# A change to a kernel

A Trainium2 kernel in raw Bass. Each change is traced through the code before it is run; then its result is given, and at the end why.

## The inputs

The reference program's inputs, by name, type and shape:

~~~text
x: float32 [2048, 256]
adj: float32 [2048, 2048]
L0_gnn_W_neigh: float32 [256, 256]
L0_gnn_b_neigh: float32 [256]
L0_gnn_W_self: float32 [256, 256]
L0_gnn_b_self: float32 [256]
L0_ffn_Wg: float32 [256, 8]
L0_ffn_bg: float32 [8]
L0_ffn_W1: float32 [8, 256, 1024]
L0_ffn_b1: float32 [8, 1024]
L0_ffn_W2: float32 [8, 1024, 256]
L0_ffn_b2: float32 [8, 256]
~~~

## The kernel

This version passes the check below. Parts that the changes do not touch are left out, as marked.

~~~python
from contextlib import ExitStack
import concourse.bass as bass
from concourse import mybir
F32 = mybir.dt.float32
F32R = mybir.dt.float32r
BF16 = mybir.dt.bfloat16
I32 = mybir.dt.int32
U32 = mybir.dt.uint32
ALU = mybir.AluOpType
ACT = mybir.ActivationFunctionType
AX = mybir.AxisListType
Rows = bass.IndirectOffsetOnAxis
P = 128
EPS = 1e-5
TOPK = 2
SLOT = 2 * P
NOWHERE = 1 << 20
def gnn_moe_kernel(nc, x, adj_t, wn_t, ws_t, b_neigh, b_self, wg, bg, w12, b1_t, b2, out):
    N, D = x.shape
    E, F = b1_t.shape[0], b1_t.shape[1] * b1_t.shape[2]
    T = N // P
    DC = D // P
    FC = F // P
    G1 = D + 2
    HALF = N // 2
    WW = DC * F + FC * D
    WCH = WW // 4
    SLOTS = (TOPK * N + E * SLOT - 1) // SLOT
    NS = SLOTS + 1
    PAIR_ROWS = E * N + SLOT
    assert T % 2 == 0 and SLOTS % 2 == 1 and DC == 2 and FC % 2 == 0 and WCH == F
    z_rows = nc.dram_tensor("z_rows", (N, D), F32, kind="Internal").ap()
    pairs = nc.dram_tensor("pairs", (PAIR_ROWS, 4), F32, kind="Internal").ap()
    with ExitStack() as ctx:
        def sb(name, shape, dt=F32):
            return ctx.enter_context(nc.sbuf_tensor(name, shape, dt))
        def sem(name):
            return ctx.enter_context(nc.semaphore(name))
        def sems(name, n=2):
            return [sem(f"{name}{j}") for j in range(n)]
# ... lines 41 to 79 left out
        tri = sb("tri", [1, E, E])
        iota_s = sb("iota_s", [1, NS])
        tb8 = sb("tb8", [1, 2, E, E])
        cnt = sb("cnt", [1, 3, E])
        ge = sb("ge", [1, 2, NS, E])
        tab_f = sb("tab_f", [1, 4, NS])
        tab = sb("tab", [1, 2, NS], I32)
        w_raw = sb("w_raw", [P, 2, WW])
        b1_sb = sb("b1_sb", [P, 2, FC])
        b2_sb = sb("b2_sb", [P, 2, D])
        slot_pair = sb("slot_pair", [P, 2, 2, 4])
        kept = sb("kept", [P, 2, 2], I32)
        zg = sb("zg", [P, 2, 2, D])
        h_raw = sb("h_raw", [P, 2, 2 * SLOT])
        h_hi = sb("h_hi", [P, FC, SLOT], F32R)
        h_lo = sb("h_lo", [P, FC, SLOT], F32R)
        ex = sb("ex", [P, 2, 2])
        den = sb("den", [P, 2])
# ... lines 98 to 102 left out
        def adj_split(b, part):
            at = T * (G1 + D) + (2 * b + part) * N
            return split[:, at:at + N]
        def w_split(b, part):
            return split[:, (2 * b + part) * WW:(2 * b + part + 1) * WW]
# ... lines 108 to 110 left out
        bank = [ctx.enter_context(nc.psum_tensor(f"bank{j}", [P, 512], F32)) for j in range(8)]
# ... lines 112 to 135 left out
        table_ready = sem("table_ready")
        w_in, b_in, pair_in = sems("w_in"), sems("b_in"), sems("pair_in")
        w_hi_ready, w_lo_ready = sem("w_hi_ready"), sem("w_lo_ready")
        z_got = [sems(f"z_got{b}_") for b in range(2)]
        zt_ps, zt_hi_ready, zt_lo_ready = sem("zt_ps"), sem("zt_hi_ready"), sem("zt_lo_ready")
        hid_ps, hid_relu, hid_hi, hid_lo = sem("hid_ps"), sem("hid_relu"), sem("hid_hi"), sem("hid_lo")
        ex_ready, coef_step = sem("ex_ready"), sem("coef_step")
        y_ps, y_biased, y_ready = sem("y_ps"), sem("y_biased"), sem("y_ready")
        y_added = sems("y_added")
        idx_kept = sem("idx_kept")
        passed = {e: sem(f"passed_{e}") for e in ("sp", "pool", "dve")}
        NQ = FC // 2
        RELUS = [2 + 6 * (q // 2) + 4 * (q % 2) for q in range(NQ)]
        CHOICE = 4
        LN2 = 8
        def settle(eng, name):
            eng.sem_inc(passed[name], 1)
        with nc.Block() as block:
            @block.sync
            def _(sp):
                x_v = x.rearrange("(t p) d -> p t d", p=P)
                for j in range(4):
                    sp.dma_start(x_sb[:, 4 * j:4 * j + 4, :], x_v[:, 4 * j:4 * j + 4, :]).then_inc(x_in[j], 16)
                sp.dma_start(gw_raw[:, :, 0:D], wn_t.rearrange("(c p) f -> p c f", p=P)).then_inc(gw_in, 16)
                sp.dma_start(gw_raw[:, :, D:2 * D], ws_t.rearrange("(c p) f -> p c f", p=P)).then_inc(gw_in, 16)
                sp.dma_start(bias_n[:], b_neigh[None, :].to_broadcast([P, D])).then_inc(bias_in, 16)
                sp.dma_start(bias_s[:], b_self[None, :].to_broadcast([P, D])).then_inc(bias_in, 16)
                sp.dma_start(wg_sb[:], wg.rearrange("(c p) e -> p c e", p=P)).then_inc(bias_in, 16)
                sp.dma_start(bg_sb[:], bg[None, :].to_broadcast([P, E])).then_inc(bias_in, 16)
                for b in range(2):
                    sp.dma_start(adj_raw[:, b, :], adj_t[b]).then_inc(adj_in[b], 16)
                sp.wait_ge(fill_ready, 2)
                sp.dma_start(pairs.rearrange("(p r) w -> p r w", p=P), fill[:]).then_inc(fill_out, 16)
                sp.dma_start(w_raw[:, 0, :], w12[0]).then_inc(w_in[0], 16)
                sp.dma_start(b1_sb[:, 0, :], b1_t[0]).then_inc(b_in[0], 16)
                sp.dma_start(b2_sb[:, 0, :], b2[0:1, :].to_broadcast([P, D])).then_inc(b_in[0], 16)
                for b in range(2):
                    sp.wait_ge(adj_lo, 2 * b + 2)
                    sp.dma_start(adj_raw[:, b, :], adj_t[2 + b]).then_inc(adj_in[b], 16)
                def store(i, b):
                    sp.wait_ge(z_ready, i + 1)
                    sp.dma_start(out[bass.ds(i * P, P), :], x1[:, b, :]).then_inc(x1_out[b], 16)
                    sp.dma_start(z_rows[bass.ds(i * P, P), :], z[:, b, :]).then_inc(z_out[b], 16)
# ... lines 179 to 183 left out
                for i in range(T - 4, T):
                    store(i, i % 2)
                def load_pairs(b, at):
                    rows = pairs[bass.ds(at, SLOT), :].rearrange("(j p) w -> p j w", p=P)
                    sp.dma_start(slot_pair[:, b, :, :], rows).then_inc(pair_in[b], 16)
                def first_row(s):
                    return sp.value_load(tab[0:1, 1, bass.ds(s, 1)], min_val=0, max_val=E * N)
                def expert(s):
                    return sp.value_load(tab[0:1, 0, bass.ds(s, 1)], min_val=0, max_val=E - 1)
                def load_weights(b, e):
                    sp.dma_start(w_raw[:, b, :], w12[bass.ds(e, 1)].rearrange("a p n -> (a p) n")).then_inc(w_in[b], 16)
                def hold(s, value):
                    sp.wait_ge(s, value)
                    settle(sp, "sp")
                def ahead(s, b, two=True):
                    if two:
                        hold(w_lo_ready, 4 * s + 4)
                        load_weights(b, expert(s + 2))
                        hold(zt_ps, s + 1)
                        hold(idx_kept, s + 1)
                        hold(ex_ready, s + 1)
                        load_pairs(b, first_row(s + 2))
                    if not isinstance(s, int) or s >= 1:
                        hold(y_biased, s)
                    e = expert(s + 1)
                    sp.dma_start(b1_sb[:, 1 - b, :], b1_t[bass.ds(e, 1)].rearrange("a p n -> (a p) n")).then_inc(b_in[1 - b], 16)
                    sp.dma_start(b2_sb[:, 1 - b, :], b2[bass.ds(e, 1), :].to_broadcast([P, D])).then_inc(b_in[1 - b], 16)
                for b in range(2):
                    for c in range(TOPK):
                        sp.wait_ge(pair_out[b][c], 16 * T // 2)
                load_pairs(0, 0)
                sp.wait_ge(table_ready, 1)
                load_pairs(1, first_row(1))
                load_weights(1, expert(1))
                for s in range(2):
                    ahead(s, s)
                with sp.Fori(1, (SLOTS - 3) // 2) as k:
                    for b in range(2):
                        ahead(2 * k + b, b)
                ahead(SLOTS - 3, 0)
                ahead(SLOTS - 2, 1, two=False)
                for j in range(2):
                    sp.wait_ge(y_added[j], 16 * SLOTS)
                    sp.wait_ge(x1_out[j], 16 * T // 2)
            @block.gpsimd
            def _(pool):
                pool.memset(ones[:], 1.0).then_inc(ones_ready, 1)
                pool.memset(ident[:], 0.0).then_inc(fill_ready, 1)
                pool.memset(upper[:], 1.0)
                pool.memset(fill[:], 0.0)
                pool.memset(pair[:], 0.0)
                pool.memset(zg[:], 0.0)
                pool.memset(tri[:], 1.0)
                pool.memset(g_hi[:, :, D:D + 1].bitcast(F32), 1.0)
                pool.memset(g_hi[:, :, D + 1:D + 2].bitcast(F32), 0.0)
                pool.iota(thr[:], [[SLOT, 8]], base=0, channel_multiplier=0, allow_small_or_imprecise_dtypes=True)
                pool.iota(iota_s[:], [[1, NS]], base=0, channel_multiplier=0, allow_small_or_imprecise_dtypes=True)
                pool.iota(iota_e[:], [[1, E]], base=0, channel_multiplier=0, allow_small_or_imprecise_dtypes=True)
                pool.iota(base0[:], [[N, E]], base=0, channel_multiplier=0, allow_small_or_imprecise_dtypes=True)
                pool.iota(first_rows[:], [[N // P, E]], base=0, channel_multiplier=0, allow_small_or_imprecise_dtypes=True)
                pool.memset(others[:], 1.0)
                pool.memset(eps[:], EPS)
                pool.iota(tokens[:], [[P, T]], base=0, channel_multiplier=1).then_inc(consts, 1)
                pool.wait_ge(consts, 1)
                pool.memset(fill[:, :, 0:1].bitcast(I32), NOWHERE).then_inc(fill_ready, 1)
                pool.affine_select(ident[:], ident[:], [[-1, P]], ALU.not_equal, 1.0, base=0, channel_multiplier=1)
                pool.affine_select(upper[:], upper[:], [[1, P]], ALU.is_gt, 0.0, base=0, channel_multiplier=-1)
# ... lines 251 to 254 left out
                def scatter(i, b, k):
# ... lines 256 to 260 left out
                    pool.tensor_tensor(pair[:, b, :, 1], top[:, b, 1:2].to_broadcast([P, TOPK]), t0.to_broadcast([P, TOPK]), ALU.subtract)
                    pool.tensor_tensor(pair[:, b, :, 2], top[:, b, 0:TOPK], t0.to_broadcast([P, TOPK]), ALU.subtract).then_inc(pair_ready, 1)
                    pool.wait_ge(pair_ready, i + 1)
                    pool.wait_ge(slot_ready, i + 1)
                    settle(pool, "pool")
                    for c in range(TOPK):
                        pool.indirect_dma_start(pairs, Rows(slot_i[:, b, c:c + 1], 0), pair[:, b, c, :],
                                                None).then_inc(pair_out[b][c], 16)
                with pool.Fori(0, T // 2) as k:
                    for b in range(2):
                        scatter(2 * k + b, b, k)
                for b in range(2):
                    pool.wait_ge(z_out[b], 16 * T // 2)
                    pool.wait_ge(x1_out[b], 16 * T // 2)
                def gather(s, b, k):
                    pool.wait_ge(pair_in[b], 16 * k + 16)
                    if not isinstance(s, int) or s >= 2:
                        pool.wait_ge(zt_ps, s - 1)
                    settle(pool, "pool")
                    for j in range(2):
                        pool.indirect_dma_start(zg[:, b, j, :], None, z_rows, Rows(slot_pair[:, b, j, 0:1].bitcast(I32), 0),
                                                bounds_check=N - 1, oob_is_err=False).then_inc(z_got[b][j], 16)
                def add(s, b):
                    pool.wait_ge(y_ready, 2 * s + 2)
                    settle(pool, "pool")
                    for j in range(2):
                        pool.indirect_dma_start(out, Rows(kept[:, b, j:j + 1], 0), y_c[:, b, j, :], None,
                                                bounds_check=N - 1, oob_is_err=False,
                                                compute_op=ALU.add).then_inc(y_added[j], 16)
                    for j in range(2):
                        pool.wait_ge(y_added[j], 16 * s + 16)
                    settle(pool, "pool")
                def keep(b):
                    pool.tensor_copy(kept[:, b, :, None], slot_pair[:, b, :, 0:1].bitcast(I32)).then_inc(idx_kept, 1)
                for b in range(2):
                    gather(b, b, 0)
                    keep(b)
                def turn(s, b, k, more=True):
                    if more:
                        gather(s + 2, b, k + 1)
                    pool.wait_ge(idx_kept, s + 1)
                    add(s, b)
                    if more:
                        keep(b)
                with pool.Fori(0, (SLOTS - 3) // 2) as k:
                    for b in range(2):
                        turn(2 * k + b, b, k)
                turn(SLOTS - 3, 0, (SLOTS - 3) // 2)
                turn(SLOTS - 2, 1, 0, more=False)
                turn(SLOTS - 1, 0, 0, more=False)
            @block.scalar
            def _(act):
                act.wait_ge(ones_ready, 1)
                act.activation(warm[:, 0:1], ones[:, 0:1], ACT.Sqrt)
                act.wait_ge(gw_in, 32)
                act.activation(gw_hi[:], gw_raw[:], ACT.Copy).then_inc(gw_split, 1)
                act.wait_ge(var_all, 1)
                act.activation(ln[:, 1, :], ln[:, 0, :], ACT.Sqrt).then_inc(std_all, 1)
                def rows_high(i, b):
                    act.wait_ge(ht_ps, i + 1)
                    act.activation(zt[:, 2 * D * b:2 * D * b + D], bank[b][:, 0:D], ACT.Copy).then_inc(ht_hi, 1)
                def features_high(i, b):
                    act.wait_ge(gs_ps, i + 1)
                    act.activation(g_hi[:, bass.ds(i, 1), 0:D], bank[2 + b][:, None, 0:D], ACT.Copy).then_inc(g_hi_ready, 1)
                rows_high(0, 0)
                with act.Fori(0, T // 2 - 1) as k:
# ... lines 327 to 332 left out
                def high(i, b, half, k):
                    act.wait_ge(adj_in[b], 16 * k + 16)
                    cols = slice(half * HALF, half * HALF + HALF)
                    act.activation(adj_split(b, 0)[:, cols], adj_raw[:, b, cols], ACT.Copy).then_inc(adj_hi, 1)
                def root(i):
                    act.wait_ge(var_ready, i + 1)
                    act.activation(sm[:, 4:5], mv[:, 0, 1:2], ACT.Sqrt, bias=eps[:]).then_inc(std_ready, 1)
                def logits_in(i):
                    act.wait_ge(zt_r_ps, i + 1)
                    act.activation(ztf[:], bank[6][:, 0:D], ACT.Copy).then_inc(zt_r_sb, 1)
# ... lines 343 to 364 left out
                act.activation(warm[:, 1:2], ones[:, 0:1], ACT.Exp)
                def high_w(b, c, k):
                    act.wait_ge(w_in[b], 16 * k + 16)
                    cols = slice(c * WCH, c * WCH + WCH)
                    act.activation(w_split(b, 0)[:, cols], w_raw[:, b, cols], ACT.Copy).then_inc(w_hi_ready, 1)
                def high_z(s):
                    act.wait_ge(zt_ps, s + 1)
                    act.activation(zt[:, 0:2 * D], bank[6][:], ACT.Copy).then_inc(zt_hi_ready, 1)
                def slot(s, b, k, more=True):
                    act.wait_ge(pair_in[b], 16 * k + 16)
                    if not isinstance(s, int) or s >= 1:
                        act.wait_ge(coef_step, 3 * s)
                    act.activation(ex[:], slot_pair[:, b, :, 1:3], ACT.Exp).then_inc(ex_ready, 1)
                    act.wait_ge(b_in[b], 32 * k + 32)
                    if more:
                        act.wait_ge(y_ps, s)
                    for q in range(NQ):
                        act.wait_ge(hid_ps, NQ * s + q + 1)
                        if not isinstance(s, int) or s > 0 or q >= 2:
                            act.wait_ge(hid_lo, NQ * s + q - 1)
                        for c in range(2):
                            act.activation(h_raw[:, q % 2, c * SLOT:c * SLOT + SLOT], bank[2 + q][:, c * SLOT:c * SLOT + SLOT],
                                           ACT.Relu, bias=b1_sb[:, b, 2 * q + c:2 * q + c + 1]).then_inc(hid_relu, 1)
                            if q % 2:
                                act.activation(h_hi[:, 2 * q + c, :], bank[2 + q][:, c * SLOT:c * SLOT + SLOT],
                                               ACT.Relu, bias=b1_sb[:, b, 2 * q + c:2 * q + c + 1]).then_inc(hid_relu, 1)
                        if q == 0 and (not isinstance(s, int) or s >= 1):
                            results(s - 1, 1 - b)
                    if more:
                        high_w(1 - b, 0, k + b)
                        high_w(1 - b, 1, k + b)
                        high_z(s + 1)
                        high_w(1 - b, 2, k + b)
                        high_w(1 - b, 3, k + b)
                def results(s, b):
                    act.wait_ge(y_biased, s + 1)
                    act.wait_ge(coef_step, 3 * s + 3)
                    if not isinstance(s, int) or s >= 2:
                        act.wait_ge(y_added[0], 16 * s - 16)
                        act.wait_ge(y_added[1], 16 * s - 16)
                    for j in range(2):
                        act.activation(y_c[:, b, j, :], y_b[:, j * D:j * D + D], ACT.Copy,
                                       scale=coef[:, b, j:j + 1]).then_inc(y_ready, 1)
                act.wait_ge(acc_done, T)
                for c in range(4):
                    high_w(0, c, 0)
                high_z(0)
                for s in range(2):
                    slot(s, s, 0)
                with act.Fori(1, SLOTS // 2) as k:
                    for b in range(2):
                        slot(2 * k + b, b, k)
                slot(SLOTS - 1, 0, SLOTS // 2, more=False)
                results(SLOTS - 1, 0)
            @block.vector
            def _(dve):
                own = [0]
                def link(ins):
                    own[0] += 1
                    ins.then_inc(dve_own, 1)
                    dve.wait_ge(dve_own, own[0])
# ... lines 426 to 432 left out
                link(last)
                dve.tensor_scalar(ln[:, 0, :], mv[:, :, 1], EPS, None, ALU.add).then_inc(var_all, 1)
                dve.wait_ge(std_all, 1)
                link(dve.reciprocal(ln[:, 1, :], ln[:, 1, :]))
# ... lines 437 to 440 left out
                def normed(i, b):
                    dve.tensor_scalar(hn[:, b, None, :], x_sb[:, bass.ds(i, 1), :], mv[:, bass.ds(i, 1), 0], ln[:, 3, bass.ds(i, 1)],
                                      ALU.subtract, ALU.mult).then_inc(hn_ready, 1)
# ... lines 444 to 448 left out
                link(dve.tensor_tensor(bias[:], bias_n[:], bias_s[:], ALU.add))
                def rows_low(i, b, more=True):
                    dve.wait_ge(ht_hi, i + 1)
                    dve.tensor_tensor(zt[:, 2 * D * b + D:2 * D * b + 2 * D], bank[b][:, 0:D], zt[:, 2 * D * b:2 * D * b + D],
                                      ALU.subtract).then_inc(ht_lo, 1)
                    if more:
                        normed(i + 2, b)
                def features(i, b):
                    dve.wait_ge(g_hi_ready, i + 1)
                    dve.tensor_tensor(g_lo[:, bass.ds(i, 1), :], bank[2 + b][:, None, 0:D], g_hi[:, bass.ds(i, 1), 0:D],
                                      ALU.subtract)
                    dve.tensor_tensor(self_sb[:, bass.ds(i, 1), :], bank[2 + b][:, None, D:2 * D], bias[:, None, :],
                                      ALU.add).then_inc(g_done, 1)
                rows_low(0, 0)
                with dve.Fori(0, T // 2 - 2) as k:
# ... lines 464 to 470 left out
                def low(i, b, half, k):
                    dve.wait_ge(adj_hi, 2 * i + half + 1)
                    cols = slice(half * HALF, half * HALF + HALF)
                    dve.tensor_tensor(adj_split(b, 1)[:, cols], adj_raw[:, b, cols], adj_split(b, 0)[:, cols],
                                      ALU.subtract).then_inc(adj_lo, 1)
# ... lines 476 to 481 left out
                def pick(i, b, step):
                    if step > 0:
                        dve.wait_ge(route, CHOICE * i + step)
                    if step == 0:
                        dve.wait_ge(logit_ps, i + 1)
                        dve.tensor_tensor(lg[:], bank[7][:, 0:E], bg_sb[:], ALU.add).then_inc(route, 1)
                    if step == 1:
                        if not isinstance(i, int) or i >= 2:
# ... lines 490 to 495 left out
                    if step == 3:
                        dve.tensor_tensor(hot[:], iota_e[:, None, :].to_broadcast([P, TOPK, E]),
                                          top_i[:, 0:TOPK, None].to_broadcast([P, TOPK, E]), ALU.is_equal).then_inc(route, 1)
                    if step == 4:
                        dve.tensor_tensor(mask[:, b, :], hot[:, 0, :], hot[:, 1, :], ALU.add).then_inc(mask_ready, 1)
                def place(i, b, k, step):
                    if step == 0:
                        dve.wait_ge(rank_ps, i + 1)
                        dve.tensor_tensor(hot_pos[:], hot[:], bank[5][:, None, 0:E].to_broadcast([P, TOPK, E]),
                                          ALU.mult).then_inc(hot_used, 1)
                    if step == 1:
                        if not isinstance(i, int) or i >= 2:
                            for c in range(TOPK):
                                dve.wait_ge(pair_out[b][c], 16 * k)
                        dve.wait_ge(hot_used, i + 1)
                        with nc.allow_low_precision(reason="row numbers, exact in float32 and as integers"):
                            dve.tensor_reduce(slot_i[:, b, :], hot_pos[:], AX.X, ALU.add).then_inc(slot_ready, 1)
                def turn(i, b, k, choose=True, placed=True, lows=True):
                    def after(n, plain=False):
                        dve.wait_ge(dve_own, LN2 * i + first + n)
                        if plain:
                            settle(dve, "dve")
                    dve.wait_ge(acc_done, i + 1)
                    dve.tensor_scalar(sm[:, 0:1], bank[b][:, D:D + 1], EPS, None, ALU.add).then_inc(dve_own, 1)
                    if placed:
                        place(i - 3, 1 - b, k + b - 2, 0)
                    after(1)
                    dve.reciprocal(sm[:, 1:2], sm[:, 0:1]).then_inc(dve_own, 1)
                    if choose:
                        pick(i - 2, b, 0)
                    after(2)
                    dve.scalar_tensor_tensor(out=xt[:, None, :], in0=bank[b][:, None, 0:D], scalar=sm[:, 1:2],
                                             in1=self_sb[:, bass.ds(i, 1), :], op0=ALU.mult, op1=ALU.add).then_inc(acc_read, 1)
                    if placed:
                        place(i - 3, 1 - b, k + b - 2, 1)
                    if choose:
                        pick(i - 2, b, 1)
                    dve.wait_ge(acc_read, i + 1)
                    dve.wait_ge(x1_out[b], 16 * k)
                    dve.wait_ge(z_out[b], 16 * k)
                    dve.scalar_tensor_tensor(out=x1[:, b, None, :], in0=xt[:, None, :], scalar=0.0, in1=x_sb[:, bass.ds(i, 1), :],
                                             op0=ALU.max, op1=ALU.add).then_inc(dve_own, 1)
                    if choose:
                        pick(i - 2, b, 2)
                    if lows:
                        low(i + 2, b, 0, k + 1)
                    after(3)
                    dve.bn_stats(stats[:, 0, :], x1[:, b, :]).then_inc(dve_own, 1)
                    if choose:
                        pick(i - 2, b, 3)
                    after(4, plain=True)
                    dve.bn_aggr(mv[:, 0, :], stats[:, 0, :]).then_inc(var_ready, 1)
                    if choose:
                        pick(i - 2, b, 4)
                    if lows:
                        low(i + 2, b, 1, k + 1)
                    dve.wait_ge(std_ready, i + 1)
                    dve.reciprocal(sm[:, 5:6], sm[:, 4:5]).then_inc(dve_own, 1)
                    after(5)
                    dve.scalar_tensor_tensor(out=sm[:, 6:7], in0=sm[:, 5:6], scalar=-0.5, in1=sm[:, 5:6],
                                             op0=ALU.mult, op1=ALU.mult).then_inc(dve_own, 1)
                    after(6)
                    dve.scalar_tensor_tensor(out=sm[:, 7:8], in0=mv[:, 0, 1:2], scalar=EPS, in1=sm[:, 6:7],
                                             op0=ALU.add, op1=ALU.mult).then_inc(dve_own, 1)
                    after(7)
                    dve.scalar_tensor_tensor(out=sm[:, 8:9], in0=sm[:, 7:8], scalar=1.5, in1=sm[:, 5:6],
                                             op0=ALU.add, op1=ALU.mult).then_inc(dve_own, 1)
                    after(8)
                    dve.tensor_scalar(z[:, b, :], x1[:, b, :], mv[:, 0, 0:1], sm[:, 8:9], ALU.subtract,
                                      ALU.mult).then_inc(z_ready, 1)
# ... lines 566 to 579 left out
                def tlink(ins):
                    tn[0] += 1
                    ins.then_inc(table_own, 1)
                    dve.wait_ge(table_own, tn[0])
                r0 = slice(0, 1)
                dve.wait_ge(rank_ps, T + 1)
                tlink(dve.tensor_tensor(cnt[:, 0, :], bank[5][r0, 0:E], base0[r0, :], ALU.subtract))
                tlink(dve.tensor_tensor(tb8[:, 0], cnt[:, 0, :, None].to_broadcast([1, E, E]), thr[:, None, :].to_broadcast([1, E, 8]), ALU.is_gt))
                tlink(dve.tensor_reduce(cnt[:, 1, :], tb8[:, 0], AX.X, ALU.add))
                tlink(dve.tensor_tensor(tb8[:, 1], tri[:], cnt[:, 1, None, :].to_broadcast([1, E, E]), ALU.mult))
                tlink(dve.tensor_reduce(cnt[:, 2, :], tb8[:, 1], AX.X, ALU.add))
                tlink(dve.tensor_tensor(ge[:, 0], iota_s[:, :, None].to_broadcast([1, NS, E]), cnt[:, 2, None, :].to_broadcast([1, NS, E]), ALU.is_ge))
                dve.tensor_reduce(tab_f[:, 0, :], ge[:, 0], AX.X, ALU.add)
                tlink(dve.tensor_tensor(ge[:, 1], ge[:, 0], cnt[:, 1, None, :].to_broadcast([1, NS, E]), ALU.mult))
                tlink(dve.tensor_reduce(tab_f[:, 1, :], ge[:, 1], AX.X, ALU.add))
                tlink(dve.tensor_tensor(tab_f[:, 2, :], iota_s[:], tab_f[:, 1, :], ALU.subtract))
                tlink(dve.tensor_scalar(tab_f[:, 2, :], tab_f[:, 2, :], float(SLOT), None, ALU.mult))
                tlink(dve.scalar_tensor_tensor(out=tab_f[:, 3, :], in0=tab_f[:, 0, :], scalar=float(N), in1=tab_f[:, 2, :],
                                               op0=ALU.mult, op1=ALU.add))
                dve.tensor_scalar(tab[:, 0, :], tab_f[:, 0, :], float(E - 1), None, ALU.min)
                dve.tensor_scalar(tab[:, 1, :], tab_f[:, 3, :], float(E * N), None, ALU.min).then_inc(table_ready, 1)
                def low_w(b, c, s):
                    dve.wait_ge(w_hi_ready, 4 * s + c + 1)
                    cols = slice(c * WCH, c * WCH + WCH)
                    dve.tensor_tensor(w_split(b, 1)[:, cols], w_raw[:, b, cols], w_split(b, 0)[:, cols],
                                      ALU.subtract).then_inc(w_lo_ready, 1)
                def low_z(s):
                    dve.wait_ge(zt_hi_ready, s + 1)
                    dve.tensor_tensor(zt[:, 2 * D:4 * D], bank[6][:], zt[:, 0:2 * D], ALU.subtract).then_inc(zt_lo_ready, 1)
                def slot(s, b, k, more=True):
                    dve.wait_ge(ex_ready, s + 1)
                    if not isinstance(s, int) or s >= 2:
                        dve.wait_ge(y_ready, 2 * s - 2)
                    dve.tensor_scalar(den[:], ex[:, :, 0], 1.0, None, ALU.add).then_inc(coef_step, 1)
                    dve.wait_ge(coef_step, 3 * s + 1)
                    dve.reciprocal(den[:], den[:]).then_inc(coef_step, 1)
                    dve.wait_ge(coef_step, 3 * s + 2)
                    dve.tensor_tensor(coef[:, b, :], den[:], ex[:, :, 1], ALU.mult).then_inc(coef_step, 1)
                    for q in range(NQ):
                        dve.wait_ge(hid_relu, RELUS[-1] * s + RELUS[q])
                        raw = h_raw[:, q % 2, :]
                        hi = h_hi[:, 2 * q:2 * q + 2, :].rearrange("p a t -> p (a t)")
                        if q % 2 == 0:
                            dve.tensor_copy(hi, raw).then_inc(hid_hi, 1)
                            dve.wait_ge(hid_hi, NQ // 2 * s + q // 2 + 1)
                        dve.tensor_tensor(h_lo[:, 2 * q:2 * q + 2, :].rearrange("p a t -> p (a t)"), raw, hi,
                                          ALU.subtract).then_inc(hid_lo, 1)
                    if more:
                        low_w(1 - b, 0, s + 1)
                        low_w(1 - b, 1, s + 1)
                        low_z(s + 1)
                        low_w(1 - b, 2, s + 1)
                        low_w(1 - b, 3, s + 1)
                    dve.wait_ge(y_ps, s + 1)
                    if not isinstance(s, int) or s >= 1:
                        dve.wait_ge(y_ready, 2 * s)
                    dve.tensor_tensor(y_b[:].rearrange("p (j d) -> p j d", j=2), bank[b][:].rearrange("p (j d) -> p j d", j=2),
                                      b2_sb[:, b, None, :].to_broadcast([P, 2, D]), ALU.add).then_inc(y_biased, 1)
                for c in range(4):
                    low_w(0, c, 0)
                low_z(0)
                for s in range(2):
                    slot(s, s, 0)
                with dve.Fori(1, SLOTS // 2) as k:
                    for b in range(2):
                        slot(2 * k + b, b, k)
                slot(SLOTS - 1, 0, SLOTS // 2, more=False)
            @block.tensor
            def _(pe):
                pe.wait_ge(consts, 2)
                def rows_t(i, b):
                    pe.wait_ge(hn_ready, i + 1)
                    if not isinstance(i, int) or i >= 2:
                        pe.wait_ge(ht_lo, i - 1)
                    for c in range(DC):
                        last = pe.transpose(bank[b][:, c * P:c * P + P], hn[:, b, c * P:c * P + P], ident[:])
                    last.then_inc(ht_ps, 1)
                def products(out_ap, terms):
                    for n, (o, w, m) in enumerate(terms):
                        last = pe.matmul(o, w, m, start=(n == 0), stop=(n == len(terms) - 1), skip_group_check=True)
                    return last
                def features(i, b):
                    pe.wait_ge(ht_lo, i + 1)
                    if not isinstance(i, int) or i >= 2:
                        pe.wait_ge(g_done, i - 1)
                    hi, lo = zt[:, 2 * D * b:2 * D * b + D], zt[:, 2 * D * b + D:2 * D * b + 2 * D]
                    terms = []
                    for c in range(DC):
                        cc = slice(c * P, c * P + P)
                        terms += [(bank[2 + b][:], hi[:, cc], gw_hi[:, c, :]), (bank[2 + b][:], hi[:, cc], gw_lo[:, c, :]),
                                  (bank[2 + b][:], lo[:, cc], gw_hi[:, c, :])]
                    products(None, terms).then_inc(gs_ps, 1)
                pe.wait_ge(gw_split, 2)
                rows_t(0, 0)
# ... lines 674 to 683 left out
                def aggregate(b, j0, j1):
                    hi, lo = adj_split(b, 0), adj_split(b, 1)
                    for j in range(j0, j1):
                        jj = slice(j * P, j * P + P)
                        pe.matmul(bank[b][:, 0:G1], hi[:, jj], g_hi[:, j, :], start=(j == 0), stop=False, skip_group_check=True)
                        pe.matmul(bank[b][:, 0:D], hi[:, jj], g_lo[:, j, :], start=False, stop=False, skip_group_check=True)
                        last = pe.matmul(bank[b][:, 0:G1], lo[:, jj], g_hi[:, j, :], start=False, stop=(j == T - 1),
                                         skip_group_check=True)
                    return last
                def transpose_z(i, b):
                    pe.wait_ge(z_ready, i + 1)
                    if not isinstance(i, int) or i >= 1:
                        pe.wait_ge(zt_r_sb, i)
                    for c in range(DC):
                        last = pe.transpose(bank[6][:, c * P:c * P + P], z[:, b, c * P:c * P + P], ident[:])
                    last.then_inc(zt_r_ps, 1)
                def logits(i):
                    pe.wait_ge(zt_r_sb, i + 1)
                    if not isinstance(i, int) or i >= 1:
                        pe.wait_ge(route, CHOICE * i - CHOICE + 1)
                    for c in range(DC):
                        last = pe.matmul(bank[7][:, 0:E], ztf[:, c * P:c * P + P], wg_sb[:, c, :], start=(c == 0), stop=(c == DC - 1))
                    last.then_inc(logit_ps, 1)
                def ranks(i, b):
                    if isinstance(i, int) and i == 0:
                        pe.matmul(bank[5][:, 0:E], ones[:], first_rows[:], start=True, stop=True, skip_group_check=True)
                    else:
                        pe.wait_ge(hot_used, i)
                        pe.matmul(bank[5][:, 0:E], others[:], mask[:, 1 - b, :], start=False, stop=True, skip_group_check=True)
                    pe.wait_ge(mask_ready, i + 1)
                    pe.matmul(bank[5][:, 0:E], upper[:], mask[:, b, :], start=False, stop=True,
                              skip_group_check=True).then_inc(rank_ps, 1)
                def tile(i, b, back=3):
                    pe.wait_ge(adj_lo, 2 * i + 1)
# ... lines 718 to 744 left out
                pe.matmul(bank[5][:, 0:E], others[:], mask[:, 1, :], start=False, stop=True,
                          skip_group_check=True).then_inc(rank_ps, 1)
                def transpose_slot(s, b, k):
                    for j in range(2):
                        pe.wait_ge(z_got[b][j], 16 * k + 16)
                    if not isinstance(s, int) or s >= 1:
                        pe.wait_ge(zt_lo_ready, s)
                    for j in range(2):
                        for c in range(DC):
                            last = pe.transpose(bank[6][:, c * SLOT + j * P:c * SLOT + j * P + P], zg[:, b, j, c * P:c * P + P], ident[:])
                    last.then_inc(zt_ps, 1)
                def slot(s, b, k, more=True):
                    w_hi, w_lo = w_split(b, 0), w_split(b, 1)
                    z_hi, z_lo = zt[:, 0:2 * D], zt[:, 2 * D:4 * D]
                    pe.wait_ge(zt_lo_ready, s + 1)
                    pe.wait_ge(w_lo_ready, 4 * s + 2)
                    for q in range(NQ):
                        if not isinstance(s, int) or s >= 1:
                            pe.wait_ge(hid_relu, RELUS[-1] * (s - 1) + RELUS[q])
                        for c in range(2):
                            o = bank[2 + q][:, c * SLOT:c * SLOT + SLOT]
                            terms = []
                            for d in range(DC):
                                f = slice(d * F + (2 * q + c) * P, d * F + (2 * q + c) * P + P)
                                t = slice(d * SLOT, d * SLOT + SLOT)
                                terms += [(o, w_hi[:, f], z_hi[:, t]), (o, w_hi[:, f], z_lo[:, t]), (o, w_lo[:, f], z_hi[:, t])]
                            last = products(o, terms)
                        last.then_inc(hid_ps, 1)
                    if more:
                        transpose_slot(s + 1, 1 - b, k + b)
                    pe.wait_ge(w_lo_ready, 4 * s + 4)
                    if not isinstance(s, int) or s >= 2:
                        pe.wait_ge(y_biased, s - 1)
                    for j in range(2):
                        o = bank[b][:, j * D:j * D + D]
                        t = slice(j * P, j * P + P)
                        for c in range(FC):
                            if j == 0 and c % 2 == 0:
                                pe.wait_ge(hid_lo, NQ * s + c // 2 + 1)
                            d = slice(DC * F + c * D, DC * F + c * D + D)
                            pe.matmul(o, h_hi[:, c, t], w_hi[:, d], start=(c == 0), stop=False, skip_group_check=True)
                            pe.matmul(o, h_hi[:, c, t], w_lo[:, d], start=False, stop=False, skip_group_check=True)
                            last = pe.matmul(o, h_lo[:, c, t], w_hi[:, d], start=False, stop=(c == FC - 1), skip_group_check=True)
                    last.then_inc(y_ps, 1)
                transpose_slot(0, 0, 0)
                for s in range(2):
                    slot(s, s, 0)
                with pe.Fori(1, SLOTS // 2) as k:
                    for b in range(2):
                        slot(2 * k + b, b, k)
                slot(SLOTS - 1, 0, SLOTS // 2, more=False)
def kernel(x, adj, L0_gnn_W_neigh, L0_gnn_b_neigh, L0_gnn_W_self, L0_gnn_b_self, L0_ffn_Wg, L0_ffn_bg,
           L0_ffn_W1, L0_ffn_b1, L0_ffn_W2, L0_ffn_b2):
    import numpy as np
    import concourse.bacc as bacc
    from concourse.bass_utils import run_bass_kernel_spmd
    x, adj, w1, b1, w2, b2 = (np.asarray(a) for a in (x, adj, L0_ffn_W1, L0_ffn_b1, L0_ffn_W2, L0_ffn_b2))
    n, (e, d, f) = x.shape[0], w1.shape
    t, dc, fc = n // P, d // P, f // P
    arrays = {
        "x": x,
        "adj_t": adj.reshape(t, P, t, P).transpose(0, 3, 2, 1).reshape(t, P, n),
        "wn_t": np.asarray(L0_gnn_W_neigh).T,
        "ws_t": np.asarray(L0_gnn_W_self).T,
        "b_neigh": np.asarray(L0_gnn_b_neigh),
        "b_self": np.asarray(L0_gnn_b_self),
        "wg": np.asarray(L0_ffn_Wg),
        "bg": np.asarray(L0_ffn_bg),
        "w12": np.concatenate([w1.reshape(e, dc, P, f).transpose(0, 2, 1, 3).reshape(e, P, dc * f),
                               w2.reshape(e, fc, P, d).transpose(0, 2, 1, 3).reshape(e, P, fc * d)], axis=2),
        "b1_t": b1.reshape(e, fc, P).transpose(0, 2, 1),
        "b2": b2,
    }
    nc = bacc.Bacc("TRN2", target_bir_lowering=False, num_devices=1)
    args = {}
    for name, a in arrays.items():
        arrays[name] = a = np.ascontiguousarray(a)
        args[name] = nc.dram_tensor(name, a.shape, mybir.dt.from_np(a.dtype), kind="ExternalInput").ap()
    out = nc.dram_tensor("out", x.shape, F32, kind="ExternalOutput").ap()
    gnn_moe_kernel(nc, out=out, **args)
    return run_bass_kernel_spmd(nc, [arrays], core_ids=[0]).results[0]["out"]
~~~

## The check

Each version is built for the chip and then run in the instruction-level simulator with its race detector on. The run must end, and the outputs must be finite and agree with the reference within bounds. A version can fail by a data race, a semaphore race, a deadlock, NaN or inf, wrong values, a read of memory that it has not written, or a refusal by the build. The simulator fills memory that was never written with NaN and refuses most reads of bytes that still belong to an earlier tile.

## Change 1, to the kernel above

~~~diff
--- before.py
+++ after.py
@@ -26,9 +26,10 @@
     WW = DC * F + FC * D
     WCH = WW // 4
     SLOTS = (TOPK * N + E * SLOT - 1) // SLOT
-    NS = SLOTS + 1
+    TURNS = (SLOTS + 1) // 2
+    NS = 2 * TURNS + 2
     PAIR_ROWS = E * N + SLOT
-    assert T % 2 == 0 and SLOTS % 2 == 1 and DC == 2 and FC % 2 == 0 and WCH == F
+    assert T % 2 == 0 and DC == 2 and FC % 2 == 0 and WCH == F
     z_rows = nc.dram_tensor("z_rows", (N, D), F32, kind="Internal").ap()
     pairs = nc.dram_tensor("pairs", (PAIR_ROWS, 4), F32, kind="Internal").ap()
     with ExitStack() as ctx:
@@ -84,6 +85,10 @@
         ge = sb("ge", [1, 2, NS, E])
         tab_f = sb("tab_f", [1, 4, NS])
         tab = sb("tab", [1, 2, NS], I32)
+        turn_slot = sb("turn_slot", [1, TURNS])
+        used = sb("used", [1, TURNS])
+        last_f = sb("last_f", [1, 1])
+        last_turn = sb("last_turn", [1, 1], I32)
         w_raw = sb("w_raw", [P, 2, WW])
         b1_sb = sb("b1_sb", [P, 2, FC])
         b2_sb = sb("b2_sb", [P, 2, D])
@@ -150,6 +155,9 @@
         LN2 = 8
         def settle(eng, name):
             eng.sem_inc(passed[name], 1)
+        def last_of(eng):
+            eng.wait_ge(table_ready, 1)
+            return eng.value_load(last_turn[0:1, 0:1], min_val=0, max_val=TURNS - 1)
         with nc.Block() as block:
             @block.sync
             def _(sp):
@@ -195,14 +203,15 @@
                 def hold(s, value):
                     sp.wait_ge(s, value)
                     settle(sp, "sp")
-                def ahead(s, b, two=True):
-                    if two:
-                        hold(w_lo_ready, 4 * s + 4)
-                        load_weights(b, expert(s + 2))
-                        hold(zt_ps, s + 1)
-                        hold(idx_kept, s + 1)
-                        hold(ex_ready, s + 1)
-                        load_pairs(b, first_row(s + 2))
+                def ahead(s, b):
+                    hold(w_lo_ready, 4 * s + 4)
+                    if isinstance(s, int) and s == 0:
+                        gathered(1)
+                    load_weights(b, expert(s + 2))
+                    hold(zt_ps, s + 1)
+                    hold(idx_kept, s + 1)
+                    hold(ex_ready, s + 1)
+                    load_pairs(b, first_row(s + 2))
                     if not isinstance(s, int) or s >= 1:
                         hold(y_biased, s)
                     e = expert(s + 1)
@@ -214,16 +223,21 @@
                 load_pairs(0, 0)
                 sp.wait_ge(table_ready, 1)
                 load_pairs(1, first_row(1))
+                last = last_of(sp)
+                def gathered(b):
+                    for j in range(2):
+                        sp.wait_ge(z_got[b][j], 16)
+                    settle(sp, "sp")
+                gathered(0)
                 load_weights(1, expert(1))
                 for s in range(2):
                     ahead(s, s)
-                with sp.Fori(1, (SLOTS - 3) // 2) as k:
-                    for b in range(2):
-                        ahead(2 * k + b, b)
-                ahead(SLOTS - 3, 0)
-                ahead(SLOTS - 2, 1, two=False)
+                with sp.Fori(1, TURNS) as k:
+                    with sp.If(k < last + 1):
+                        for b in range(2):
+                            ahead(2 * k + b, b)
                 for j in range(2):
-                    sp.wait_ge(y_added[j], 16 * SLOTS)
+                    hold(y_added[j], 32 * last + 32)
                     sp.wait_ge(x1_out[j], 16 * T // 2)
             @block.gpsimd
             def _(pool):
@@ -238,6 +252,7 @@
                 pool.memset(g_hi[:, :, D + 1:D + 2].bitcast(F32), 0.0)
                 pool.iota(thr[:], [[SLOT, 8]], base=0, channel_multiplier=0, allow_small_or_imprecise_dtypes=True)
                 pool.iota(iota_s[:], [[1, NS]], base=0, channel_multiplier=0, allow_small_or_imprecise_dtypes=True)
+                pool.iota(turn_slot[:], [[2, TURNS]], base=0, channel_multiplier=0, allow_small_or_imprecise_dtypes=True)
                 pool.iota(iota_e[:], [[1, E]], base=0, channel_multiplier=0, allow_small_or_imprecise_dtypes=True)
                 pool.iota(base0[:], [[N, E]], base=0, channel_multiplier=0, allow_small_or_imprecise_dtypes=True)
                 pool.iota(first_rows[:], [[N // P, E]], base=0, channel_multiplier=0, allow_small_or_imprecise_dtypes=True)
@@ -295,19 +310,14 @@
                 for b in range(2):
                     gather(b, b, 0)
                     keep(b)
-                def turn(s, b, k, more=True):
-                    if more:
-                        gather(s + 2, b, k + 1)
-                    pool.wait_ge(idx_kept, s + 1)
-                    add(s, b)
-                    if more:
-                        keep(b)
-                with pool.Fori(0, (SLOTS - 3) // 2) as k:
-                    for b in range(2):
-                        turn(2 * k + b, b, k)
-                turn(SLOTS - 3, 0, (SLOTS - 3) // 2)
-                turn(SLOTS - 2, 1, 0, more=False)
-                turn(SLOTS - 1, 0, 0, more=False)
+                last = last_of(pool)
+                with pool.Fori(0, TURNS) as k:
+                    with pool.If(k < last + 1):
+                        for b in range(2):
+                            gather(2 * k + b + 2, b, k + 1)
+                            pool.wait_ge(idx_kept, 2 * k + b + 1)
+                            add(2 * k + b, b)
+                            keep(b)
             @block.scalar
             def _(act):
                 act.wait_ge(ones_ready, 1)
@@ -370,13 +380,13 @@
                 def high_z(s):
                     act.wait_ge(zt_ps, s + 1)
                     act.activation(zt[:, 0:2 * D], bank[6][:], ACT.Copy).then_inc(zt_hi_ready, 1)
-                def slot(s, b, k, more=True):
+                def slot(s, b, k):
                     act.wait_ge(pair_in[b], 16 * k + 16)
                     if not isinstance(s, int) or s >= 1:
                         act.wait_ge(coef_step, 3 * s)
                     act.activation(ex[:], slot_pair[:, b, :, 1:3], ACT.Exp).then_inc(ex_ready, 1)
                     act.wait_ge(b_in[b], 32 * k + 32)
-                    if more:
+                    if not isinstance(s, int) or s >= 1:
                         act.wait_ge(y_ps, s)
                     for q in range(NQ):
                         act.wait_ge(hid_ps, NQ * s + q + 1)
@@ -390,12 +400,11 @@
                                                ACT.Relu, bias=b1_sb[:, b, 2 * q + c:2 * q + c + 1]).then_inc(hid_relu, 1)
                         if q == 0 and (not isinstance(s, int) or s >= 1):
                             results(s - 1, 1 - b)
-                    if more:
-                        high_w(1 - b, 0, k + b)
-                        high_w(1 - b, 1, k + b)
-                        high_z(s + 1)
-                        high_w(1 - b, 2, k + b)
-                        high_w(1 - b, 3, k + b)
+                    high_w(1 - b, 0, k + b)
+                    high_w(1 - b, 1, k + b)
+                    high_z(s + 1)
+                    high_w(1 - b, 2, k + b)
+                    high_w(1 - b, 3, k + b)
                 def results(s, b):
                     act.wait_ge(y_biased, s + 1)
                     act.wait_ge(coef_step, 3 * s + 3)
@@ -411,11 +420,12 @@
                 high_z(0)
                 for s in range(2):
                     slot(s, s, 0)
-                with act.Fori(1, SLOTS // 2) as k:
-                    for b in range(2):
-                        slot(2 * k + b, b, k)
-                slot(SLOTS - 1, 0, SLOTS // 2, more=False)
-                results(SLOTS - 1, 0)
+                last = last_of(act)
+                with act.Fori(1, TURNS) as k:
+                    with act.If(k < last + 1):
+                        for b in range(2):
+                            slot(2 * k + b, b, k)
+                results(2 * last + 1, 1)
             @block.vector
             def _(dve):
                 own = [0]
@@ -588,7 +598,9 @@
                 tlink(dve.tensor_reduce(cnt[:, 1, :], tb8[:, 0], AX.X, ALU.add))
                 tlink(dve.tensor_tensor(tb8[:, 1], tri[:], cnt[:, 1, None, :].to_broadcast([1, E, E]), ALU.mult))
                 tlink(dve.tensor_reduce(cnt[:, 2, :], tb8[:, 1], AX.X, ALU.add))
+                dve.tensor_tensor(used[:], turn_slot[:], cnt[:, 2, E - 1:E].to_broadcast([1, TURNS]), ALU.is_lt)
                 tlink(dve.tensor_tensor(ge[:, 0], iota_s[:, :, None].to_broadcast([1, NS, E]), cnt[:, 2, None, :].to_broadcast([1, NS, E]), ALU.is_ge))
+                dve.tensor_reduce(last_f[:], used[:], AX.X, ALU.add)
                 dve.tensor_reduce(tab_f[:, 0, :], ge[:, 0], AX.X, ALU.add)
                 tlink(dve.tensor_tensor(ge[:, 1], ge[:, 0], cnt[:, 1, None, :].to_broadcast([1, NS, E]), ALU.mult))
                 tlink(dve.tensor_reduce(tab_f[:, 1, :], ge[:, 1], AX.X, ALU.add))
@@ -596,6 +608,7 @@
                 tlink(dve.tensor_scalar(tab_f[:, 2, :], tab_f[:, 2, :], float(SLOT), None, ALU.mult))
                 tlink(dve.scalar_tensor_tensor(out=tab_f[:, 3, :], in0=tab_f[:, 0, :], scalar=float(N), in1=tab_f[:, 2, :],
                                                op0=ALU.mult, op1=ALU.add))
+                dve.tensor_scalar(last_turn[:], last_f[:], -1.0, None, ALU.add)
                 dve.tensor_scalar(tab[:, 0, :], tab_f[:, 0, :], float(E - 1), None, ALU.min)
                 dve.tensor_scalar(tab[:, 1, :], tab_f[:, 3, :], float(E * N), None, ALU.min).then_inc(table_ready, 1)
                 def low_w(b, c, s):
@@ -606,7 +619,7 @@
                 def low_z(s):
                     dve.wait_ge(zt_hi_ready, s + 1)
                     dve.tensor_tensor(zt[:, 2 * D:4 * D], bank[6][:], zt[:, 0:2 * D], ALU.subtract).then_inc(zt_lo_ready, 1)
-                def slot(s, b, k, more=True):
+                def slot(s, b):
                     dve.wait_ge(ex_ready, s + 1)
                     if not isinstance(s, int) or s >= 2:
                         dve.wait_ge(y_ready, 2 * s - 2)
@@ -624,12 +637,11 @@
                             dve.wait_ge(hid_hi, NQ // 2 * s + q // 2 + 1)
                         dve.tensor_tensor(h_lo[:, 2 * q:2 * q + 2, :].rearrange("p a t -> p (a t)"), raw, hi,
                                           ALU.subtract).then_inc(hid_lo, 1)
-                    if more:
-                        low_w(1 - b, 0, s + 1)
-                        low_w(1 - b, 1, s + 1)
-                        low_z(s + 1)
-                        low_w(1 - b, 2, s + 1)
-                        low_w(1 - b, 3, s + 1)
+                    low_w(1 - b, 0, s + 1)
+                    low_w(1 - b, 1, s + 1)
+                    low_z(s + 1)
+                    low_w(1 - b, 2, s + 1)
+                    low_w(1 - b, 3, s + 1)
                     dve.wait_ge(y_ps, s + 1)
                     if not isinstance(s, int) or s >= 1:
                         dve.wait_ge(y_ready, 2 * s)
@@ -639,11 +651,12 @@
                     low_w(0, c, 0)
                 low_z(0)
                 for s in range(2):
-                    slot(s, s, 0)
-                with dve.Fori(1, SLOTS // 2) as k:
-                    for b in range(2):
-                        slot(2 * k + b, b, k)
-                slot(SLOTS - 1, 0, SLOTS // 2, more=False)
+                    slot(s, s)
+                last = last_of(dve)
+                with dve.Fori(1, TURNS) as k:
+                    with dve.If(k < last + 1):
+                        for b in range(2):
+                            slot(2 * k + b, b)
             @block.tensor
             def _(pe):
                 pe.wait_ge(consts, 2)
@@ -753,7 +766,7 @@
                         for c in range(DC):
                             last = pe.transpose(bank[6][:, c * SLOT + j * P:c * SLOT + j * P + P], zg[:, b, j, c * P:c * P + P], ident[:])
                     last.then_inc(zt_ps, 1)
-                def slot(s, b, k, more=True):
+                def slot(s, b, k):
                     w_hi, w_lo = w_split(b, 0), w_split(b, 1)
                     z_hi, z_lo = zt[:, 0:2 * D], zt[:, 2 * D:4 * D]
                     pe.wait_ge(zt_lo_ready, s + 1)
@@ -770,8 +783,7 @@
                                 terms += [(o, w_hi[:, f], z_hi[:, t]), (o, w_hi[:, f], z_lo[:, t]), (o, w_lo[:, f], z_hi[:, t])]
                             last = products(o, terms)
                         last.then_inc(hid_ps, 1)
-                    if more:
-                        transpose_slot(s + 1, 1 - b, k + b)
+                    transpose_slot(s + 1, 1 - b, k + b)
                     pe.wait_ge(w_lo_ready, 4 * s + 4)
                     if not isinstance(s, int) or s >= 2:
                         pe.wait_ge(y_biased, s - 1)
@@ -789,10 +801,11 @@
                 transpose_slot(0, 0, 0)
                 for s in range(2):
                     slot(s, s, 0)
-                with pe.Fori(1, SLOTS // 2) as k:
-                    for b in range(2):
-                        slot(2 * k + b, b, k)
-                slot(SLOTS - 1, 0, SLOTS // 2, more=False)
+                last = last_of(pe)
+                with pe.Fori(1, TURNS) as k:
+                    with pe.If(k < last + 1):
+                        for b in range(2):
+                            slot(2 * k + b, b, k)
 def kernel(x, adj, L0_gnn_W_neigh, L0_gnn_b_neigh, L0_gnn_W_self, L0_gnn_b_self, L0_ffn_Wg, L0_ffn_bg,
            L0_ffn_W1, L0_ffn_b1, L0_ffn_W2, L0_ffn_b2):
     import numpy as np
~~~

### Trace

1. Hunks in order.
   - Constants: `TURNS = (SLOTS + 1) // 2`, `NS = 2 * TURNS + 2`; the odd-SLOTS assert goes.
   - New SBUF tensors on one partition: `turn_slot`, `used`, `last_f`, `last_turn`.
   - `last_of` waits on `table_ready` and loads `last_turn`.
   - SP: `ahead` loses `two`; `gathered` waits on `z_got`; the loop runs to TURNS under `If`; the final wait is `32 * last + 32` on `y_added`.
   - Pool: an iota for `turn_slot`; one guarded loop replaces `turn` and its tail.
   - Scalar: the `more` branches become unconditional, the `y_ps` wait depends on `s >= 1`, and `results(2 * last + 1, 1)` ends the stream.
   - Vector: three instructions produce `last_turn`; its slots are guarded.
   - PE: the extra transpose is unconditional; its slots are guarded.

2. Sizes. `x_sb` is filled in four groups of four tiles, so T = 16 and N = 2048. `thr` has 8 entries against E, so E = 8. SLOTS = (4096 + 2048 - 1) // 256 = 23, TURNS = 12, NS = 26. The old loop `Fori(1, SLOTS // 2)` followed by slot 22 shows that the end is exclusive, so `Fori(1, TURNS)` gives k = 1 to 11. SBUF growth is about 400 bytes per partition, mostly `ge` at 128, `tab_f` at 32 and two arrays of 48.

3. Is `last` right? `ge` counts experts with s >= `cnt[2]`, and `tab_f[2]` subtracts the slots of those experts. So `cnt[2]` is an inclusive running sum and `cnt[:, 2, E - 1:E]` is the number of used slots, 16 to 23. With 23, turn slots 0, 2, ..., 22 are all less: 12, minus 1 gives 11. With 17, nine are less: `last` = 8, slots 0 to 17. With 16, `last` = 7, slots 0 to 15. All used slots are covered, and the value stays within `max_val=TURNS - 1`.

4. Who writes the new names before they are read? `turn_slot` is a Pool iota ahead of the `tokens` iota that increments `consts`. Cores are per-core FIFO, and that completion needs all cores. PE waits `consts, 2` and later raises `rank_ps`, on which Vector waits `T + 1` before the table. `cnt[2]` is linked just before `used`. `used` is unlinked, but the following linked `ge[:, 0]` completes after it. The Trainium skill states that the Vector queue is strict FIFO, yet warns that a same-engine read of the previous result needs a semaphore. That wait stands between `used` and `tensor_reduce(last_f[:], used[:], ...)`. `last_f` then has linked instructions through `tab_f[:, 3, :]` before `last_turn` reads it.

5. Can an engine load `last_turn` early? Two Vector instructions follow it, and the second increments `table_ready`. FIFO execution places the `last_turn` write before that completion, and every `last_of` waits for it. Vector's own load takes the same wait. The single-element operands are fp32 in SBUF, converted to int32 on one write; the values are small integers.

6. Table bounds. For k = 11, b = 1, s = 23: `expert(25)`, `first_row(25)`, with 26 columns. For s beyond the used slots the expert clamps to 7 and the row to 16384, and `PAIR_ROWS` = 16640 leaves exactly 256 rows there. Those rows hold NOWHERE from `fill`, so gathers and adds drop them under `bounds_check=N - 1`. `zg` keeps zeros or older finite rows, so nothing unwritten is transposed.

7. SP start. `gathered(0)` waits `z_got[0][j]` at 16. Gather 0 needs `pair_in[0]` at 16, issued by `load_pairs(0, 0)` earlier, plus the x1 and z stores already issued. Gather 1 needs only `load_pairs(1, first_row(1))`, also earlier, so `gathered(1)` in `ahead(0)` does not wait on SP's own later work. Could gather 2 meet the first wait? It needs `pair_in[0]` at 32, loaded in `ahead(0)` afterwards. Gather 3 likewise follows `ahead(1)`. The counts are unambiguous.

8. Middle turn, k = 5, slots 10 and 11. Pool's `gather(12)` waits `pair_in[0]` at 112: loads for slots 0, 2, ..., 12 are seven, the last from `ahead(10)`. That needs `w_lo_ready` 44, `zt_ps` 11, `idx_kept` 11 and `ex_ready` 11. Pool has kept 12 indices by then, two initially and ten in turns 0 to 4. PE transposed slot 10 during slot 9. All are met without gather 12.

9. Final turn, `last` = L. `ahead(2L+1)` holds `w_lo_ready` 8L+8; Vector converts through slot 2L+2, reaching 8L+12. `zt_ps` 2L+2 is met, since PE's slot 2L+1 transposes slot 2L+2, reaching 2L+3. That transpose waits `z_got[0]` at 16(L+1)+16, which `gather(2L+2)` provides. `gather(2L+3)` wants `pair_in[1]` at 16L+32 and `zt_ps` 2L+2; both exist. Scalar's `high_w(0, ...)` for slot 2L+2 waits `w_in[0]` at 16(L+2), the initial load plus those of `ahead(0)`, ..., `ahead(2L)`.

10. Tail results. Inside slot s Scalar runs `results(s - 1, 1 - b)`; after the loop it runs slot 2L+1 with b = 1, the correct parity. It needs `y_biased` 2L+2, `coef_step` 6L+6, and `y_added` 32L. Adds through slot 2L-1 give 32L before Pool needs the new result. Scalar then raises `y_ready` to 4L+4, which is what `add(2L+1, 1)` awaits. Then `y_added` reaches 16(2L+2) = 32L+32, equal to SP's last wait.

11. Does an unconditional conversion overwrite weights still in use? `high_w(1 - b, ...)` in slot s replaces the split used by slot s-1. `act.wait_ge(y_ps, s)` orders that with PE's last matmul of slot s-1; at s = 0 there is no earlier user, and aggregation is behind `acc_done`. Vector's low half follows `w_hi_ready`. For `zt`, `zt_ps` s+2 comes after PE's hidden products of slot s+1, because matmuls complete in order. Bank 6 is freed by `zt_lo_ready`.

12. Overwrites by the extra loads: the final `load_pairs` follow gather (through `zt_ps`), `idx_kept` and `ex_ready`. The final b1 and b2 load goes to parity 0 after `y_biased` 2L+1, which means slot 2L is finished. `w_raw[1]` is loaded after `w_lo_ready` 8L+8. The last weight load, bias load and gather have no consumer; nothing later touches those buffers either, so no conflicting pair exists.

13. Skipped trips. Each engine evaluates `k < last + 1` from the same value, so k above L changes no semaphore on any engine. Python scoping of `last` is harmless: `link(last)` on Vector precedes its reassignment, and PE's helper functions bind their own `last`.

14. The parts of `pick`, `scatter` and `tile` left out are untouched by the diff. Whether the builder accepts `If` and `value_load` on every engine is not shown by the Trainium skill; no printed line argues against it.

15. Forecast: a pass. The riskiest new access is the sequencers' read of `last_turn`, closed by `eng.wait_ge(table_ready, 1)`; next is the extra lookahead gather of slot 2L+2, closed by the matching unconditional `ahead`. Residual doubt lies with the builder and the unconsumed final DMAs.

Verdict before the run: it passes the check (chance of passing: 80 in 100).

### Result

The version failed with a semaphore race.

~~~text
SemaphoreRace: The program ends on core 0 but no engine of the core is ordered after these semaphore increments. Wait for each on core 0 before the program ends (a plain Pool drain also waits for Pool's own DMAs):
  semaphore $152 b_in0: SP (I-455) (incremented it to 336), SP (I-460) (incremented it to 352)
~~~

## Trying a fix

The message names two SP increments of `b_in0`, to 336 and 352, that nothing is ordered after when the program ends. `b_in[0]` gets 32 from the first b1 and b2 loads and 32 from each odd `ahead`, so 32 * last + 64 in all; 352 gives `last` = 9. Scalar waits `32 * k + 32`, at most 320. Dropping `two=False` and the tail made `ahead(2 * last + 1)` load biases for a slot that never runs, after SP's last awaited pair load. SP must wait for the full count before it ends. SP is the place because it issues these loads and knows `last`. The last loads on `w_in[1]` and gather on `z_got[1][j]` likewise have no direct wait: each reaches 16 * last + 32, and is mended alike.

~~~diff
--- before.py
+++ after.py
@@ -237,5 +237,8 @@
                         for b in range(2):
                             ahead(2 * k + b, b)
+                hold(w_in[1], 16 * last + 32)
+                hold(b_in[0], 32 * last + 64)
                 for j in range(2):
+                    hold(z_got[1][j], 16 * last + 32)
                     hold(y_added[j], 32 * last + 32)
                     sp.wait_ge(x1_out[j], 16 * T // 2)
~~~

For `last` = 9 the new wait on `b_in[0]` asks for 352, the very total in the message, so both increments are counted before SP ends. The waits on `w_in[1]` and `z_got[1][j]` ask for 176, which eleven loads and eleven gathers reach. A wrong total would deadlock, but each is issued without needing SP beyond this point. The remaining risk is a fault hidden behind the end-of-program report, such as wrong values; it weighs little, since the run reached its end. Chance of passing: 90 in 100.

The patched version passed the check.

The run confirms that the three waits together end the race and that the new counts are reached; the patched version was not run on a chip. The wait on `b_in[0]` is the one that answers the message. The message names neither `w_in[1]` nor `z_got[1][j]`, so it does not ask for the waits on them. "A wrong total would deadlock" holds only for a total that is too high; one that is too low would leave increments uncounted. "Dropping `two=False`" is loose: `two` never guarded the bias loads. Skipping the bias loads in the last `ahead` would remove the two increments that the message names; that was not run.

## Why change 1 failed

Under this check every DMA's increment must have some engine of its core ordered after it before the program ends; the message asks for this for the two increments of `b_in0`.

What protected these lines before was a consumer: `ahead(SLOTS - 2, 1, two=False)` loaded the biases that Scalar awaited in slot 22. The outputs do not depend on the extra loads. The Trainium skill's DMA page says that a semaphore must be 0 at first DMA use; what a late landing does on a chip was not tried.

The trace in hindsight. Step 12 went wrong. It found that "The last weight load, bias load and gather have no consumer" and closed with "so no conflicting pair exists". It took a DMA to matter only through a conflicting access to its buffer and never asked who waits for its semaphore before the end.

Step 9 made the needed count for `w_in[0]`, where Scalar's lookahead does reach the final value, and not for `b_in[0]`, whose last 32 no wait reaches. The last increments of `w_in[1]` and `z_got[1][j]` have no wait for their value either, but the message does not name them.

Step 10 checked SP's final wait for the value of `y_added` only, not for which DMAs it leaves unordered. Step 15 named "the unconsumed final DMAs" as residual doubt but still forecast a pass.

Step 11 is off by one: in slot s PE issues the hidden products of slot s and then `transpose_slot(s + 1, ...)`, so `zt_ps` s+2 comes after the hidden products of slot s, not of slot s+1. Its conclusion stands, since those are the products that read the `zt` being replaced. The deciding counts of steps 3, 8 and 9 hold.

To carry over. When a change makes the last loop trip prefetch for a slot that never runs, compare each DMA semaphore's final value with the largest value any engine waits for before the program ends. Where no wait reaches the final value, ask whether anything else orders an engine of the core after the increment. An unread buffer does not excuse an increment that no engine is ordered after under this check.
